# A change to a kernel

A Trainium2 kernel in raw Bass. Each change is traced through the code before it is run; then its result is given, and at the end why.

## The inputs

From the reference program:

~~~python
kernel_name = 'mk_pixart_resid_d1_seqx_r4_c5c29e'
~~~

The reference program's inputs, by name, type and shape:

~~~text
x: float32 [8, 256, 512]
ctx_2048: float32 [8, 256, 512]
itok_B_779_1933: int32 [8]
L0_ffn_gate_w: float32 [512, 8]
L0_ffn_w1: float32 [8, 512, 2048]
L0_ffn_b1: float32 [8, 2048]
L0_ffn_w2: float32 [8, 2048, 512]
L0_ffn_b2: float32 [8, 512]
L0_ffn_wd: float32 [8, 512, 32]
L0_ffn_wu: float32 [8, 32, 512]
L0_ffn_sw1: float32 [512, 2048]
L0_ffn_sb1: float32 [2048]
L0_ffn_sw2: float32 [2048, 512]
L0_ffn_sb2: float32 [512]
L0_ffn_swd: float32 [512, 32]
L0_ffn_swu: float32 [32, 512]
~~~

## The kernel

This version passes the check below. Parts that the changes do not touch are left out, as marked.

~~~python
from contextlib import ExitStack
import concourse.bass as bass
from concourse import mybir
import numpy as np
F32 = mybir.dt.float32
BF16 = mybir.dt.bfloat16
I32 = mybir.dt.int32
ALU = mybir.AluOpType
ACT = mybir.ActivationFunctionType
X_AXIS = mybir.AxisListType.X
P = 128
B, C, L = 8, 256, 512
T, D = B * C, L
HEADS, HD = 8, 32
GROUPS = T // P
GH = P // HD
QT = L // P
SCALE = 1.0 / (64 ** 0.5 * float(np.log(20)))
EPS = 1e-5
E, TOPK, RANK = 8, 2, 32
F = 4 * D
CAP = int(T * 1.25 / E)
SLOTS = TOPK * CAP
CH = SLOTS // P
KB, FB = D // P, F // P
PASS = 256
GPP = PASS // P
# ... lines 28 to 31 left out
        self.sem, self.step, self.value = sem, step, 0
    def now(self):
        return self, self.value
class Queue:
    def __init__(self):
        self.items, self.passed = [], {}
    def wait(self, *marks):
        for signal, value in marks:
            if self.passed.get(signal, 0) < value:
                self.passed[signal] = value
                self.items.append((None, signal.sem, value, None))
    def do(self, instruction, *args, done=None, **kwargs):
        self.items.append((instruction, args, kwargs, done))
        if done is not None:
            done.value += done.step
            return done.now()
    def issue(self, engine):
        for instruction, a, b, done in self.items:
# ... lines 50 to 55 left out
def build(nc, x, ctx_in, itok, gate_w, w1, b1, w2, b2, wd, wu, sw1, sb1, sw2, sb2, swd, swu, out):
    stack = ExitStack()
    with stack:
        def sb(name, shape, dt):
            return stack.enter_context(nc.sbuf_tensor(name, shape, dt))
        def signal(name, step=1):
            return Signal(stack.enter_context(nc.semaphore(name)), step)
        def dma_signal(name):
            return signal(name, 16)
        pe, act, dve, pool, sp = Queue(), Queue(), Queue(), Queue(), Queue()
        mm, tr = nc.tensor.matmul, nc.tensor.transpose
        dv, ac, gp = nc.vector, nc.scalar, nc.gpsimd
# ... lines 68 to 71 left out
        w1h, w1l = sb("w1h", [P, KB, F], BF16), sb("w1l", [P, KB, F], BF16)
        w2h, w2l = sb("w2h", [P, FB, D], BF16), sb("w2l", [P, FB, D], BF16)
# ... lines 74 to 77 left out
        hh, hl = (hidden[:, k * FB * SLOTS:(k + 1) * FB * SLOTS].rearrange("p (f n) -> p f n", n=SLOTS) for k in range(2))
        hf = [sb(f"hf{i}", [P, SLOTS], F32) for i in range(2)]
# ... lines 80 to 84 left out
        before = sb("before", [P, P], BF16)
# ... lines 86 to 88 left out
        sb1rows, sb1cols = sb("sb1rows", [FB, P], F32), sb("sb1cols", [P, FB], F32)
# ... lines 90 to 109 left out
        NX, NS = 4, 4
        xin = [at(f"xin{i}", [P, L], F32, 4) for i in range(NX)]
        cin = [at(f"cin{i}", [P, L], F32, 4) for i in range(2)]
        xn = at("xn", [P, L], F32, 4)
        routing_start = offset[0]
        QS = [at(f"QS{i}", [P, GH, L], BF16, 2) for i in range(NS)]
        KS = [at(f"KS{i}", [P, GH, L], BF16, 2) for i in range(NS)]
        VT = [at(f"VT{i}", [P, 2, QT, P], BF16, 2) for i in range(2)]
        prob = [at(f"prob{i}", [P, L], F32, 4) for i in range(3)]
        shh, shl = (hidden[:, k * FB * PASS:(k + 1) * FB * PASS].rearrange("p (f n) -> p f n", n=PASS) for k in range(2))
        NPH = 8
        spare = hidden[:, 2 * FB * PASS:2 * FB * PASS + 2 * NPH * L].rearrange("p (n l) -> p n l", l=L)
        ph = [spare[:, i, :] for i in range(NPH)]
# ... lines 123 to 126 left out
        rden = at("rden", [P, L], F32, 4)
# ... lines 128 to 130 left out
        stat = at("stat", [P, 2, 6], F32, 4)
        mv = at("mv", [P, 2, 4], F32, 4)
# ... lines 133 to 136 left out
        NST = 3
        stage = [at(f"stage{i}", [P, 2048], F32, 4) for i in range(NST)]
        xg = at("xg", [P, CH, 2 * D], BF16, 2)
        eth = [at(f"eth{i}", [P, KB, SLOTS], BF16, 2) for i in range(2)]
        etl = [at(f"etl{i}", [P, KB, SLOTS], BF16, 2) for i in range(2)]
        PB = stack.enter_context(nc.psum_tensor("banks", [P, 8, 512], F32))
        def bank(i):
            return PB[:, i, :]
        s_const = signal("s_const")
        s_pool = signal("s_pool")
        s_dve = signal("s_dve")
        s_act = signal("s_act")
        s_small = dma_signal("s_small")
        def fill(view, value):
            pool.do(gp.memset, view, value, done=s_pool)
            pool.wait(s_pool.now())
        small = []
        small.append(sp.do(nc.sync.dma_start, scale_i[:, :], itok.rearrange("(a b) -> a b", a=1).partition_broadcast(P).rearrange("p a b -> p (a b)"), done=s_small))
        small.append(sp.do(nc.sync.dma_start, gate[:, :, :], gate_w.rearrange("(k p) e -> p k e", p=P), done=s_small))
        small.append(sp.do(nc.sync.dma_start, b1rows[:, :], b1.rearrange("e (c p) -> (e c) p", p=P), done=s_small))
        small.append(sp.do(nc.sync.dma_start, sb1rows[:, :], sb1.rearrange("(c p) -> c p", p=P), done=s_small))
        small.append(sp.do(nc.sync.dma_start, b2f[0:E, :], b2, done=s_small))
        small.append(sp.do(nc.sync.dma_start, b2f[E:E + 1, :], sb2.rearrange("(a d) -> a d", a=1), done=s_small))
        loaded_small = small[-1]
        fill(ident[:, :], 0.0)
        pool.do(gp.affine_select, out=ident[:, :], in_=ident[:, :], compare_op=ALU.not_equal, fill=1.0,
                base=0, pattern=[[-1, P]], channel_multiplier=1, done=s_pool)
        pool.wait(s_pool.now())
        pool.do(gp.tensor_copy, identb[:, :], ident[:, :], done=s_const)
        fill(before[:, :], 0.0)
        pool.do(gp.affine_select, out=before[:, :], in_=before[:, :], compare_op=ALU.is_ge, fill=1.0,
# ... lines 168 to 175 left out
        for i in range(NS):
            fill(KS[i][96:P, :, :], 1.0)
        constants = s_pool.now()
        for queue in (dve, pe, act):
            queue.wait(s_const.now(), constants)
        s_scale = signal("s_scale")
        dve.wait(loaded_small)
        m = dve.do(dv.tensor_copy, scale_f[:, :], scale_i[:, :], done=s_dve)
        act.wait(m)
        m = act.do(ac.activation, scales[:, :], scale_f[:, :], ACT.Ln, done=s_act)
        dve.wait(m)
        m_scale = dve.do(dv.tensor_scalar, scales[:, :], scales[:, :], SCALE, None, ALU.mult, done=s_scale)
        act.wait(m_scale)
        def step(*args, **kwargs):
# ... lines 190 to 195 stand in the diff
        m_b2 = step(dv.tensor_tensor, b2parts[:, 2, :], b2f[:, :], b2parts[:, 1, :], ALU.subtract)
        s_bias = signal("s_bias")
        s_biasc = signal("s_biasc")
        pe.wait(loaded_small)
        pe.do(tr, bank(3)[:, 0:P], b1rows[:, :], ident[:, :])
        m = pe.do(tr, bank(3)[:, P:P + FB], sb1rows[:, :], ident[0:FB, 0:FB], done=s_bias)
        dve.wait(m)
        dve.do(dv.tensor_copy, b1cols[:, :], bank(3)[:, 0:P], done=s_biasc)
        m_biascols = dve.do(dv.tensor_copy, sb1cols[:, :], bank(3)[:, P:P + FB], done=s_biasc)
        act.wait(m_biascols)
        s_x = [dma_signal(f"s_x{i}") for i in range(NX)]
        s_c = [dma_signal(f"s_c{i}") for i in range(2)]
        s_rstd = signal("s_rstd")
        s_split = signal("s_split")
# ... lines 210 to 215 stand in the diff
        s_out = signal("s_out")
        s_x1st = [dma_signal(f"s_x1st{i}") for i in range(2)]
        s_x2, s_x2r = signal("s_x2hi"), signal("s_x2lo")
        s_x2st = [dma_signal(f"s_x2st{i}") for i in range(2)]
        s_x2t, s_x2tc = signal("s_x2t"), signal("s_x2tc")
        s_gate, s_logit, s_xt = signal("s_gate"), signal("s_logit"), signal("s_xt")
        x_loaded, c_loaded, split_done, khi_done, stacked, vt_done = {}, {}, {}, {}, {}, {}
# ... lines 223 to 237 stand in the diff
                sp.wait(x2_done[g - NX], x1_stored[g - NX])
            x_loaded[g] = sp.do(nc.sync.dma_start, xin[g % NX][:, :], x_rows[rows, :], done=s_x[g % NX])
            if g >= 2:
                sp.wait(split_done[g - 2], khi_done[g - 2])
            c_loaded[g] = sp.do(nc.sync.dma_start, cin[g % 2][:, :], ctx_rows[rows, :], done=s_c[g % 2])
        def prepare(g):
            s, part = g % NS, split[g % 2]
            if g >= 2:
                dve.wait(stacked[g - 2])
# ... lines 247 to 269 stand in the diff
            for k in range(2):
                for t in range(QT):
                    at_ = (k * QT + t) * P
                    pe.do(tr, view[:, at_:at_ + P], split[g % 2][:, 2 + k, t * P:t * P + P], identb[:, :],
                          done=s_vt if (k, t) == (1, QT - 1) else None)
            vt_done[g] = s_vt.now()
            act.wait(vt_done[g])
            if g >= 2:
                act.wait(pv_done[g - 2])
            bank_free[b] = act.do(ac.activation, VT[g % 2][:, :, :, :].rearrange("p a t c -> p (a t c)"), view[:, :],
                                  ACT.Copy, done=s_vtc)
            vtc_done[g] = bank_free[b]
        pv_done, vtc_done = {}, {}
        def score_max(g, i, b):
            h, t = divmod(i, QT)
            s = g % NS
            pe.wait(stacked[g], bank_free[b])
            m = pe.do(mm, bank(b), QS[s][0:96, h, t * P:t * P + P], KS[s][0:96, h, :], start=True, stop=True, done=s_S)
            dve.wait(m)
            bank_free[b] = dve.do(dv.reduce_max, rowmax[g % 2][:, i:i + 1], bank(b), X_AXIS, done=s_max)
        def max_rows(g, b):
# ... lines 291 to 295 left out
            step(dv.tensor_scalar, MS[:, :, 0], mx, -1.0, None, ALU.mult)
            m = dve.do(dv.scalar_tensor_tensor, MS[:, :, 1], mx, -1.0, MS[:, :, 0], ALU.mult, ALU.subtract, done=s_ms)
            pe.wait(m, bank_free[b])
            for t in range(QT):
                for h in range(GH):
                    last = (t, h) == (QT - 1, GH - 1)
                    pe.do(mm, bank(b)[HD * h:HD * h + HD, t * P:t * P + P], MS[:, h * QT + t, :], identb[:, :],
                          start=True, stop=True, done=s_mrow if last else None)
            mrow_done[g] = s_mrow.now()
            act.wait(mrow_done[g])
            for h in range(GH):
                act.do(ac.activation, QS[s][96:P, h, :], bank(b)[HD * h:HD * h + HD, :], ACT.Copy, done=s_mrowc)
            bank_free[b] = s_mrowc.now()
            mrowc_done[g] = bank_free[b]
        mrowc_done = {}
        tick = {"st": 0}
        ph_mark, pl_mark, ph_read = {}, {}, {}
        def exponentials(g, i, b):
            t, h = divmod(i, GH)
            s, n = g % NS, tick["st"]
            tick["st"] += 1
            pe.wait(stacked[g], mrowc_done[g], bank_free[b])
            m = pe.do(mm, bank(b), KS[s][:, h, t * P:t * P + P], QS[s][:, h, :], start=True, stop=True, done=s_ST)
            act.wait(m)
            if n >= 3:
                act.wait(ph_mark[n - 3], pl_mark[n - 3])
# ... lines 322 to 331 stand in the diff
            if i == GH * QT - 1:
                st_done[g] = s_ST.now()
# ... lines 334 to 340 stand in the diff
            opened = set()
            for k, (b, part, src) in enumerate(work):
                for h in range(GH):
                    cols = slice(HD * h, HD * h + HD)
                    lhsT = ones[:, 0:HD] if part is None else v[:, part, t, cols]
                    last = (k, h) == (len(work) - 1, GH - 1)
                    pe.do(mm, bank(b)[cols, :], lhsT, src[(n0 + h) % NPH],
                          start=t == 0 and b not in opened, stop=t == QT - 1 and k >= 3, done=s_pv if last else None)
                opened.add(b)
            for h in range(GH):
                ph_read[n0 + h] = s_pv.now()
            if t == QT - 1:
# ... lines 353 to 382 stand in the diff
            x2 = x2s[g % 2]
            pe.wait(x2_done[g], bank_free[b])
            for k in range(KB):
                pe.do(tr, bank(b)[:, k * P:k * P + P], x2[:, k * P:k * P + P], ident[:, :], done=s_x2t if k == KB - 1 else None)
            x2t_done[g] = s_x2t.now()
            act.wait(x2t_done[g])
            if g:
                act.wait(xt_ready[g - 1], gate_done[g - 1])
            m = act.do(ac.activation, x2t[:, :, :].rearrange("p k t -> p (k t)"), bank(b), ACT.Copy, done=s_x2tc)
            pe.wait(m)
            for k in range(KB):
                pe.do(mm, bank(b)[:, 0:E], x2t[:, k, :], gate[:, k, :], start=k == 0, stop=k == KB - 1,
                      done=s_gate if k == KB - 1 else None)
            gate_done[g] = s_gate.now()
            hi, lo = xth[p % 2][:, :, col:col + P], xtl[p % 2][:, :, col:col + P]
            dve.wait(m)
            if p >= 2:
                dve.wait(pass_up_done[p - 2])
            step(dv.tensor_copy, hi, x2t[:, :, :])
            xt_ready[g] = dve.do(dv.tensor_tensor, lo, x2t[:, :, :], hi, ALU.subtract, done=s_xt)
            dve.wait(gate_done[g])
# ... lines 404 to 409 stand in the diff
        gelu_mark, h_split, low_done, y_stored = {}, {}, {}, {}
        low_read = {}
        last_down = [constants]
        w1_ready, w2_ready, wd_ready, wu_ready = {}, {}, {}, {}
        def rank_features(x_hi, x_lo, halves, units):
            n = count["rank"]
            count["rank"] += 1
            b0 = units[count["up"] % len(units)]
            count["up"] += 1
            pe.wait(wd_ready["now"], *[bank_free[b0 + j] for j in range(len(halves))])
            for j, (c0, w) in enumerate(halves):
                k = 0
                for weights, data in ((wdh, x_hi), (wdh, x_lo), (wdl, x_hi)):
                    for kb in range(KB):
                        k += 1
                        pe.do(mm, bank(b0 + j)[0:WIDE, 0:w], weights[:, kb, :], data[:, kb, c0:c0 + w],
                              start=k == 1, stop=k == 3 * KB, done=s_up if (j, k) == (len(halves) - 1, 3 * KB) else None)
            act.wait(s_up.now())
            w, total = halves[0][1], sum(w for _, w in halves)
            if n:
                act.wait(low_done[n - 1])
            m = act.do(ac.activation, lowf[:, 0:total].rearrange("p (j w) -> p j w", w=w), PB[0:WIDE, b0:b0 + len(halves), 0:w],
                       ACT.Gelu, done=s_gelu)
            for j in range(len(halves)):
                bank_free[b0 + j] = m
            o = low[n % 2]
            dve.wait(m)
            if n >= 2:
                dve.wait(low_read[n - 2])
# ... lines 439 to 445 stand in the diff
            pe.wait(w1_ready["now"][fb // 4], *[bank_free[b0 + j] for j in range(len(halves))])
            f0 = fb * P
            k = 0
            for weights, data in ((w1h, x_hi), (w1h, x_lo), (w1l, x_hi)):
                for kb in range(KB):
                    k += 1
                    for j, (c0, w) in enumerate(halves):
                        pe.do(mm, bank(b0 + j)[:, 0:w], weights[:, kb, f0:f0 + P], data[:, kb, c0:c0 + w],
# ... lines 454 to 469 stand in the diff
            count["down"] += 1
            b = ybanks[n % len(ybanks)]
            cols = slice(c * P, c * P + P)
            pe.wait(bank_free[b], low_done[rank_n], wu_ready["now"])
            pe.do(mm, bank(b), low[rank_n % 2][:, cols], wus[:, :], start=True, stop=False)
            for fb in range(FB):
                pe.wait(h_split[first_up + fb], w2_ready["now"][fb // 4])
                for k, (a, w) in enumerate(((hh, w2h), (hh, w2l), (hl, w2h))):
# ... lines 478 to 485 stand in the diff
        s_stage = [dma_signal(f"s_stage{i}") for i in range(NST)]
        s_wd, s_wu = dma_signal("s_wd"), dma_signal("s_wu")
        s_rankb = dma_signal("s_rankb")
# ... lines 489 to 495 stand in the diff
            sp.wait(*stage_free.get(i, []))
# ... lines 497 to 514 stand in the diff
            dve.wait(m, written_over)
            for j in range(3):
                step(dv.tensor_copy, wdh[:, :, j * RANK:(j + 1) * RANK], wdf[:, :, :])
            for j in range(3):
                step(dv.tensor_tensor, wdl[:, :, j * RANK:(j + 1) * RANK], wdf[:, :, :], wdh[:, :, j * RANK:(j + 1) * RANK], ALU.subtract)
            stage_free["wd"] = [s_dve.now()]
            wd_ready["now"] = s_dve.now()
        def rank_up_weights(w, bias_row, written_over):
            sp.wait(written_over, m_b2, *stage_free.get("wu", []))
            for j in range(3):
                sp.do(nc.sync.dma_start, wuf[j * RANK:(j + 1) * RANK, :], w, done=s_wu)
            wu_loaded = s_wu.now()
            for j in range(3):
                sp.do(nc.sync.dma_start, wus[96 + j:97 + j, :], b2parts[bias_row:bias_row + 1, j, :], done=s_rankb)
            dve.wait(wu_loaded, written_over)
            step(dv.tensor_copy, wus[0:WIDE, :], wuf[:, :])
            m = step(dv.tensor_tensor, wus[64:96, :], wuf[64:96, :], wus[64:96, :], ALU.subtract)
            stage_free["wu"] = [m]
            dve.wait(s_rankb.now())
            wu_ready["now"] = m
            pe.wait(s_rankb.now())
# ... lines 536 to 546 stand in the diff
            yield
        added = {}
        def store_shared(p, c):
            def store(n, b):
                y = yout[n % 3]
                m = act.do(ac.activation, y[:, :], bank(b), ACT.Copy, scale=0.2, done=s_y)
                rows = slice((p * GPP + c) * P, (p * GPP + c) * P + P)
                pool.wait(m, x1_stored[p * GPP + c])
                return m, pool.do(gp.dma_start, out[rows, :], y[:, :], accum_op=ALU.add, done=s_yst[n % 3])
            return store
        FFN_BANKS = [6, 7]
        pass_state = {}
        def shared_up(p):
            hi, lo = xth[p % 2], xtl[p % 2]
            pe.wait(*[xt_ready[p * GPP + i] for i in range(GPP)])
            halves = [(0, PASS)]
            r = rank_features(hi, lo, halves, FFN_BANKS)
# ... lines 564 to 570 stand in the diff
            first, r = pass_state[p]
            for c in range(GPP):
# ... lines 573 to 608 stand in the diff
            for _ in main:
                owed += ratio
                while owed >= 1:
                    owed -= 1
                    next(other, None)
            for _ in other:
                pass
        PV_BANKS = [(4, 5), (2, 3)]
# ... lines 617 to 624 stand in the diff
            up = shared_up(p) if p >= 0 else iter(())
            down = shared_down(p) if p >= 0 else iter(())
            if p == 0:
                for _ in weights:
                    pass
            together(without_exponentials(w) if w <= LAST else iter(()), up, 17 / 16)
            together(with_exponentials(w) if w < LAST else iter(()), down, 1)
        offset[0] = routing_start
        probs = at("probs", [P, GROUPS, E], F32, 4)
        key = at("key", [P, GROUPS, E], F32, 4)
        onehot = at("onehot", [P, GROUPS, TOPK, E], F32, 4)
        onehotb = at("onehotb", [P, GROUPS, TOPK * E], BF16, 2)
        earlier = at("earlier", [P, GROUPS, TOPK * E], BF16, 2)
        chosen = at("chosen", [P, GROUPS, TOPK * E], F32, 4)
        rank_of_e = at("rank_of_e", [P, E], F32, 4)
        first_slot = at("first_slot", [P, E], F32, 4)
        red = at("red", [P, GROUPS], F32, 4)
        rsum = at("rsum", [P, GROUPS], F32, 4)
        weight = at("weight", [P, GROUPS, TOPK], F32, 4)
        place = at("place", [P, GROUPS, TOPK], F32, 4)
        place0 = at("place0", [P, GROUPS, TOPK], F32, 4)
        keep = at("keep", [P, GROUPS, TOPK], F32, 4)
        slot_of = at("slot_of", [P, GROUPS, TOPK], I32, 4)
        entry = at("entry", [P, GROUPS, TOPK, 2], I32, 4)
        empty = at("empty", [P, E * CH, 2], I32, 4)
        zrows = at("zrows", [P, 2 * D], BF16, 2)
        attention_over = [s_pv.now(), s_ST.now(), s_x2t.now(), s_logit.now(), s_xt.now(), s_out.now(),
                          s_x2r.now(), s_ph.now(), s_pl.now(), s_mrowc.now(), s_gate.now()]
        attention_over += [s.now() for s in s_x1st + s_x2st + s_stack]
        pool.wait(*attention_over)
        s_iota = signal("s_iota")
        s_fill = dma_signal("s_fill")
        pool.do(gp.iota, rank_of_e[:, :], pattern=[[-1, E]], base=E, channel_multiplier=0,
                allow_small_or_imprecise_dtypes=True, done=s_iota)
        pool.do(gp.iota, first_slot[:, :], pattern=[[SLOTS, E]], base=0, channel_multiplier=0,
                allow_small_or_imprecise_dtypes=True, done=s_iota)
        pool.do(gp.memset, empty[:, :, 1], 0, done=s_iota)
        pool.do(gp.iota, empty[:, :, 0], pattern=[[0, E * CH]], base=T, channel_multiplier=1, done=s_iota)
        for k in range(TOPK):
            pool.do(gp.iota, entry[:, :, k, 0], pattern=[[P, GROUPS]], base=0, channel_multiplier=1, done=s_iota)
        pool.do(gp.memset, zrows[:, :], 0.0, done=s_iota)
        iotas = s_iota.now()
        sp.wait(iotas)
        sp.do(nc.sync.dma_start, table.rearrange("(e p c) two -> p e (c two)", p=P, c=CH),
              empty[:, :, :].rearrange("p (e c) two -> p e (c two)", e=E), done=s_fill)
        sp.do(nc.sync.dma_start, xn_rows[T:T + P, :], zrows[:, :], done=s_fill)
        sp.do(nc.sync.dma_start, out[T:T + P, :], zrows[:, :].bitcast(F32), done=s_fill)
        filled = s_fill.now()
        def wide(ap):
            return ap.unsqueeze(2).to_broadcast([P, GROUPS, E])
        def over_groups(ap):
            return ap.unsqueeze(1).to_broadcast([P, GROUPS, E])
# ... lines 677 to 679 left out
        m = step(dv.tensor_tensor, probs[:, :, :], lg, wide(red[:, :]), ALU.subtract)
        act.wait(m)
        m = act.do(ac.activation, probs[:, :, :], probs[:, :, :], ACT.Exp, done=s_act)
        dve.wait(m)
        step(dv.tensor_reduce, rsum[:, :], probs[:, :, :], X_AXIS, ALU.add)
        step(dv.reciprocal, rsum[:, :], rsum[:, :])
# ... lines 686 to 699 left out
        pe.wait(s_dve.now(), bank_free[7])
# ... lines 701 to 708 left out
        bank_free[7] = s_dve.now()
# ... lines 710 to 717 left out
        step(dv.tensor_scalar, slot_of[:, :, 1], place[:, :, 1], float(CAP), None, ALU.add)
# ... lines 719 to 721 left out
        for g in range(GROUPS):
            for k in range(TOPK):
                pool.do(gp.indirect_dma_start, out=table, out_offset=bass.IndirectOffsetOnAxis(ap=slot_of[:, g, k:k + 1], axis=0),
                        in_=entry[:, g, k, :], in_offset=None, bounds_check=E * SLOTS - 1, oob_is_err=False, done=s_scatter)
        s_table = dma_signal("s_table")
        sp.wait(s_scatter.now())
        m_slots = sp.do(nc.sync.dma_start, slots[:, :, :, :].rearrange("p e c two -> p e (c two)"),
                        table.rearrange("(e p c) two -> p e (c two)", p=P, c=CH), done=s_table)
        s_gather = dma_signal("s_gather")
        s_et, s_etc_h, s_etc_l = signal("s_et"), signal("s_etc_h"), signal("s_etc_l")
        HALVES = [(0, CAP), (CAP, CAP)]
        E_UNITS, E_YBANKS, E_TR = [0, 2], [4, 5], [6, 7]
        attention_over += [s_up.now(), m_slots, s_dve.now()]
        rows_stored = [s.now() for s in s_x2st]
        for queue in (pe, act, dve, pool, sp):
            queue.wait(*attention_over)
        expert_x, et_read = {}, {}
        def gather(e):
# ... lines 740 to 742 left out
            for c in range(CH):
                pool.do(gp.indirect_dma_start, out=xg[:, c, :], out_offset=None, in_=xn_rows,
# ... lines 745 to 748 left out
        def transpose_slots(e):
# ... lines 750 to 753 left out
            for c in range(CH):
                b = E_TR[c % 2]
                pe.wait(bank_free[b])
                view = bank(b).bitcast(BF16)
# ... lines 758 to 760 left out
                dst = slice(c * P, c * P + P)
                src = view.rearrange("p (a k t) -> p a k t", a=2, k=KB)
                act.wait(m)
                mh = act.do(ac.activation, eth[e % 2][:, :, dst], src[:, 0], ACT.Copy, done=s_etc_h)
                act.wait(mh)
                ml = act.do(ac.activation, etl[e % 2][:, :, dst], src[:, 1], ACT.Copy, done=s_etc_l)
                bank_free[b] = ml
            et_mark[e] = s_et.now()
            expert_x[e] = [s_etc_h.now(), s_etc_l.now()]
        def store_expert(e, c):
            def store(n, b):
                y = yout[n % 3]
                act.wait(m_slots)
                m = act.do(ac.activation, y[:, :], bank(b), ACT.Copy, scale=slots[:, e, c, 1:2].bitcast(F32), done=s_y)
                pool.wait(m, filled, *[s.now() for s in s_yst])
                return m, pool.do(gp.indirect_dma_start, out=out, out_offset=bass.IndirectOffsetOnAxis(ap=slots[:, e, c, 0:1], axis=0),
                                  in_=y[:, :], in_offset=None, bounds_check=T + P - 1, oob_is_err=True, compute_op=ALU.add,
                                  done=s_yst[n % 3])
# ... lines 779 to 785 stand in the diff
            w1_ready["now"] = w1_ready["next"]
            pe.wait(*expert_x[e])
            hi, lo = eth[e % 2], etl[e % 2]
            w2_free = last_down[0]
            r = rank_features(hi, lo, HALVES, E_UNITS)
            rank_up_weights(wu[e], e, w2_free)
            if e + 1 < E:
                gather(e + 1)
            first = count["up"]
# ... lines 795 to 808 stand in the diff
                    rank_down_weights(wd[e + 1], w1_free)
                if c == 2 and e + 1 < E:
                    transpose_slots(e + 1)
            low_read[r] = last_down[0]
        sp.wait(*[s.now() for s in s_yst + s_x1st + s_x2st + [s_fill, s_scatter]])
        block = stack.enter_context(nc.Block())
        @block.sync
        def _(engine):
            sp.issue(engine)
        @block.gpsimd
        def _(engine):
            pool.issue(engine)
        @block.scalar
        def _(engine):
            act.issue(engine)
        @block.vector
        def _(engine):
            dve.issue(engine)
        @block.tensor
        def _(engine):
# ... lines 829 to 831 left out
def kernel(**inputs):
    import concourse.bacc as bacc
    from concourse.bass_utils import run_bass_kernel_spmd
    nc = bacc.Bacc("TRN2", target_bir_lowering=False, num_devices=1, dynamic_dma_scratch_size=8192)
    arrays, args = {}, []
    for name in _INPUTS:
        a = np.ascontiguousarray(inputs[name])
        arrays[f"in_{name}"] = a
        args.append(nc.dram_tensor(f"in_{name}", a.shape, mybir.dt.from_np(a.dtype), kind="ExternalInput").ap())
    out = nc.dram_tensor("out_rows", (T + P, D), F32, kind="ExternalOutput").ap()
    build(nc, *args, out)
    r = run_bass_kernel_spmd(nc, [arrays], core_ids=[0])
    return r.results[0]["out_rows"][:T].reshape(B, C, L)
~~~

## The check

Each version is built for the chip and then run in the instruction-level simulator with its race detector on. The run must end, and the outputs must be finite and agree with the reference within bounds. A version can fail by a data race, a semaphore race, a deadlock, NaN or inf, wrong values, a read of memory that it has not written, or a refusal by the build. The simulator fills memory that was never written with NaN and refuses most reads of bytes that still belong to an earlier tile.

## Change 1, to the kernel above

~~~diff
--- before.py
+++ after.py
@@ -190,6 +190,13 @@
             mark = dve.do(*args, done=s_dve, **kwargs)
             dve.wait(mark)
             return mark
+        def chain():
+            last = []
+            def link(*args, done=s_dve, **kwargs):
+                dve.wait(*last)
+                last[:] = [dve.do(*args, done=done, **kwargs)]
+                return last[0]
+            return link
         step(dv.tensor_copy, b2parts[:, 0, :], b2f[:, :])
         step(dv.tensor_tensor, b2f[:, :], b2f[:, :], b2parts[:, 0, :], ALU.subtract)
         step(dv.tensor_copy, b2parts[:, 1, :], b2f[:, :])
@@ -210,6 +217,7 @@
         s_khi = signal("s_khi")
         s_stack = [dma_signal(f"s_stack{i}") for i in range(NS)]
         s_vt, s_vtc = signal("s_vt"), signal("s_vtc")
+        s_phv = signal("s_phv")
         s_S, s_max = signal("s_S"), signal("s_max")
         s_ms, s_mrow, s_mrowc = signal("s_ms"), signal("s_mrow"), signal("s_mrowc")
         s_ST, s_exp, s_ph, s_pl, s_pv = (signal(n) for n in ("s_ST", "s_exp", "s_ph", "s_pl", "s_pv"))
@@ -223,15 +231,19 @@
         s_released, st_done, mrow_done, out_done, x1_stored, x2_stored = {}, {}, {}, {}, {}, {}
         xt_ready = {}
         bank_free = {i: m_biascols for i in range(8)}
-        def layer_norm(src, dst, k, src_marks):
-            dve.wait(*src_marks)
-            step(dv.bn_stats, stat[:, k, :], src)
-            step(dv.bn_aggr, mv[:, k, 0:2], stat[:, k, :])
-            m = step(dv.tensor_scalar, mv[:, k, 2:3], mv[:, k, 1:2], EPS, None, ALU.add)
+        def layer_norm(src, dst, k, link):
+            link(dv.bn_stats, stat[:, k, :], src)
+            yield
+            link(dv.bn_aggr, mv[:, k, 0:2], stat[:, k, :])
+            yield
+            m = link(dv.tensor_scalar, mv[:, k, 2:3], mv[:, k, 1:2], EPS, None, ALU.add)
             pool.wait(m)
             m = pool.do(gp.tensor_tensor, mv[:, k, 3:4], mv[:, k, 2:3], half[:, :], ALU.pow, done=s_rstd)
+            yield
+            yield
             dve.wait(m)
-            return step(dv.tensor_scalar, dst, src, mv[:, k, 0:1], mv[:, k, 3:4], ALU.subtract, ALU.mult)
+            link(dv.tensor_scalar, dst, src, mv[:, k, 0:1], mv[:, k, 3:4], ALU.subtract, ALU.mult)
+            yield
         def load_group(g):
             rows = slice(P * g, P * g + P)
             if g >= NX:
@@ -247,23 +259,31 @@
                 act.wait(stacked[g - 2])
                 act.wait(vt_done[g - 2])
                 dve.wait(vt_done[g - 2])
-            layer_norm(xin[g % NX][:, :], xn[:, :], 0, [x_loaded[g]])
-            step(dv.tensor_copy, part[:, 0, :], xn[:, :])
-            dve.do(dv.tensor_tensor, part[:, 1, :], xn[:, :], part[:, 0, :], ALU.subtract, done=s_split)
+            link = chain()
+            dve.wait(x_loaded[g])
+            if g:
+                dve.wait(split_done[g - 1])
+            yield from layer_norm(xin[g % NX][:, :], xn[:, :], 0, link)
+            link(dv.tensor_copy, part[:, 0, :], xn[:, :])
             act.wait(c_loaded[g])
             khi_done[g] = act.do(ac.activation, part[:, 2, :], cin[g % 2][:, :], ACT.Copy, done=s_khi)
+            yield
+            link(dv.tensor_tensor, part[:, 1, :], xn[:, :], part[:, 0, :], ALU.subtract, done=s_split)
+            yield
             dve.wait(khi_done[g], c_loaded[g])
             split_done[g] = dve.do(dv.tensor_tensor, part[:, 3, :], cin[g % 2][:, :], part[:, 2, :],
                                    ALU.subtract, done=s_split)
+            yield
             if g >= NS:
                 sp.wait(st_done[g - NS])
             sp.wait(split_done[g], khi_done[g])
-            for h in range(GH):
-                rows = slice(HD * h, HD * h + HD)
-                for dst, parts in ((QS[s], (0, 1, 0)), (KS[s], (2, 2, 3))):
-                    for k, which in enumerate(parts):
+            for dst, parts in ((QS[s], (0, 1, 0)), (KS[s], (2, 2, 3))):
+                for k, which in enumerate(parts):
+                    for h in range(GH):
+                        rows = slice(HD * h, HD * h + HD)
                         sp.do(nc.sync.dma_start, dst[HD * k:HD * k + HD, h, :], part[rows, which, :], done=s_stack[s])
             stacked[g] = s_stack[s].now()
+            yield
         def transpose_values(g, b):
             pe.wait(split_done[g], khi_done[g], bank_free[b])
             view = bank(b).bitcast(BF16)
@@ -322,10 +342,14 @@
             m = act.do(ac.activation, prob[n % 3][:, :], bank(b), ACT.Exp, scale=scales[:, g // 2:g // 2 + 1], done=s_exp)
             bank_free[b] = m
             if n >= NPH:
-                act.wait(ph_read[n - NPH])
+                (dve if n % 2 else act).wait(ph_read[n - NPH])
                 pool.wait(ph_read[n - NPH])
-            act.wait(m)
-            ph_mark[n] = act.do(ac.activation, ph[n % NPH], prob[n % 3][:, :], ACT.Copy, done=s_ph)
+            if n % 2:
+                dve.wait(m)
+                ph_mark[n] = dve.do(dv.tensor_copy, ph[n % NPH], prob[n % 3][:, :], done=s_phv)
+            else:
+                act.wait(m)
+                ph_mark[n] = act.do(ac.activation, ph[n % NPH], prob[n % 3][:, :], ACT.Copy, done=s_ph)
             pool.wait(ph_mark[n], m)
             pl_mark[n] = pool.do(gp.tensor_tensor, pl[n % NPH], prob[n % 3][:, :], ph[n % NPH],
                                  ALU.subtract, done=s_pl)
@@ -334,7 +358,7 @@
         def weighted_values(g, t, b_out, b_sum):
             n0 = g * GH * QT + t * GH
             v = VT[g % 2]
-            pe.wait(vtc_done[g], ph_mark[n0 + GH - 1], pl_mark[n0 + GH - 1])
+            pe.wait(vtc_done[g], ph_mark[n0 + GH - 2], ph_mark[n0 + GH - 1], pl_mark[n0 + GH - 1])
             if t == 0:
                 pe.wait(bank_free[b_out], bank_free[b_sum])
             work = [(b_sum, None, ph), (b_out, 0, ph), (b_out, 1, ph), (b_sum, None, pl), (b_out, 0, pl)]
@@ -353,30 +377,36 @@
                 pv_done[g] = s_pv.now()
         def finish_attention(g, b_out, b_sum):
             rows = slice(P * g, P * g + P)
+            link = chain()
             dve.wait(pv_done[g])
-            step(dv.reciprocal, rden[:, :], bank(b_sum))
+            if g:
+                dve.wait(out_done[g - 1])
+            for q in range(QT):
+                cols = slice(q * P, q * P + P)
+                link(dv.reciprocal, rden[:, cols], bank(b_sum)[:, cols])
+                yield
             bank_free[b_sum] = s_dve.now()
             o = xin[g % NX]
-            step(dv.tensor_tensor, rden[:, :], bank(b_out), rden[:, :], ALU.mult)
-            bank_free[b_out] = s_dve.now()
-            out_done[g] = dve.do(dv.tensor_tensor, o[:, :], o[:, :], rden[:, :], ALU.add, done=s_out)
+            bank_free[b_out] = link(dv.tensor_tensor, rden[:, :], bank(b_out), rden[:, :], ALU.mult)
+            yield
+            out_done[g] = link(dv.tensor_tensor, o[:, :], o[:, :], rden[:, :], ALU.add, done=s_out)
             sp.wait(out_done[g])
             x1_stored[g] = sp.do(nc.sync.dma_start, out[rows, :], o[:, :], done=s_x1st[g % 2])
+            yield
             x2 = x2s[g % 2]
             if g >= 2:
                 dve.wait(x2t_done[g - 2])
-            m = layer_norm(o[:, :], x2[:, :], 1, [out_done[g]])
-            x2_done[g] = m
+            yield from layer_norm(o[:, :], x2[:, :], 1, link)
+            x2_done[g] = s_dve.now()
             if g >= 2:
-                act.wait(x2_stored[g - 2])
                 dve.wait(x2_stored[g - 2])
             r = x2r[g % 2]
-            act.wait(m)
-            m = act.do(ac.activation, r[:, 0, :], x2[:, :], ACT.Copy, done=s_x2)
-            dve.wait(m)
-            m = dve.do(dv.tensor_tensor, r[:, 1, :], x2[:, :], r[:, 0, :], ALU.subtract, done=s_x2r)
+            link(dv.tensor_copy, r[:, 0, :], x2[:, :])
+            yield
+            m = link(dv.tensor_tensor, r[:, 1, :], x2[:, :], r[:, 0, :], ALU.subtract, done=s_x2r)
             sp.wait(m)
             x2_stored[g] = sp.do(nc.sync.dma_start, xn_rows[rows, :], r[:, :, :].rearrange("p a d -> p (a d)"), done=s_x2st[g % 2])
+            yield
         x2t_done, x2_done = {}, {}
         def transpose_tokens(g, b):
             p, col = g // GPP, (g % GPP) * P
@@ -404,6 +434,7 @@
             bank_free[b] = dve.do(dv.tensor_copy, logits[:, g, :], bank(b)[:, 0:E], done=s_logit)
         gate_done, pass_up_done = {}, {}
         s_up, s_gelu, s_hh, s_hl = signal("s_up"), signal("s_gelu"), signal("s_hh"), signal("s_hl")
+        s_hha, s_hlp = signal("s_hha"), signal("s_hlp")
         s_down, s_y = signal("s_down"), signal("s_y")
         s_yst = [dma_signal(f"s_yst{i}") for i in range(3)]
         count = {"up": 0, "down": 0, "rank": 0}
@@ -439,7 +470,7 @@
             step(dv.tensor_copy, o[0:WIDE, 0:total], lowf[:, 0:total])
             low_done[n] = step(dv.tensor_tensor, o[HD:2 * HD, 0:total], lowf[HD:2 * HD, 0:total], o[HD:2 * HD, 0:total], ALU.subtract)
             return n
-        def up_block(x_hi, x_lo, halves, fb, units, bias, hh, hl):
+        def up_block(x_hi, x_lo, halves, fb, units, bias, hh, hl, shared=False):
             n = count["up"]
             count["up"] += 1
             b0 = units[n % len(units)]
@@ -454,16 +485,25 @@
                               start=k == 1, stop=k == 3 * KB, done=s_up if (j, k) == (len(halves) - 1, 3 * KB) else None)
             act.wait(s_up.now())
             w, total = halves[0][1], sum(w for _, w in halves)
-            if n - 2 in h_split:
-                act.wait(h_split[n - 2])
-            m = act.do(ac.activation, hf[n % 2][:, 0:total].rearrange("p (j w) -> p j w", w=w),
+            ring = 4 if total <= SLOTS // 2 else 2
+            if n - ring in h_split:
+                act.wait(h_split[n - ring])
+            h_out = hf[n % 2][:, (n % ring) // 2 * total:][:, 0:total]
+            m = act.do(ac.activation, h_out.rearrange("p (j w) -> p j w", w=w),
                        PB[:, b0:b0 + len(halves), 0:w], ACT.Gelu, bias=bias, done=s_gelu)
             for j in range(len(halves)):
                 bank_free[b0 + j] = m
-            dve.wait(m, last_down[0])
-            dve.wait(dve.do(dv.tensor_copy, hh[:, fb, 0:total], hf[n % 2][:, 0:total], done=s_hh))
-            h_split[n] = dve.do(dv.tensor_tensor, hl[:, fb, 0:total], hf[n % 2][:, 0:total], hh[:, fb, 0:total],
-                                ALU.subtract, done=s_hl)
+            if shared:
+                act.wait(m, last_down[0])
+                m = act.do(ac.activation, hh[:, fb, 0:total], h_out, ACT.Copy, done=s_hha)
+                pool.wait(m, last_down[0])
+                h_split[n] = pool.do(gp.tensor_tensor, hl[:, fb, 0:total], h_out, hh[:, fb, 0:total],
+                                     ALU.subtract, done=s_hlp)
+            else:
+                dve.wait(m, last_down[0])
+                dve.wait(dve.do(dv.tensor_copy, hh[:, fb, 0:total], h_out, done=s_hh))
+                h_split[n] = dve.do(dv.tensor_tensor, hl[:, fb, 0:total], h_out, hh[:, fb, 0:total],
+                                    ALU.subtract, done=s_hl)
             return n
         def down_chunk(c, first_up, rank_n, ybanks, store, hh, hl):
             n = count["down"]
@@ -478,8 +518,9 @@
                     last = (fb, k) == (FB - 1, 2)
                     pe.do(mm, bank(b), a[:, fb, cols], w[:, fb, :], start=False, stop=last, done=s_down if last else None)
                 yield
-            last_down[0] = s_down.now()
-            act.wait(last_down[0])
+            last_down[0] = down = s_down.now()
+            yield
+            act.wait(down)
             if n >= 3:
                 act.wait(y_stored[n - 3])
             bank_free[b], y_stored[n] = store(n, b)
@@ -489,7 +530,7 @@
         s_whi, s_wlo = signal("s_whi"), signal("s_wlo")
         count["stage"] = 0
         stage_free = {}
-        def split_weights(stages, src, dst_hi, dst_lo, written_over):
+        def load_weights(stages, src, dst_hi, dst_lo, written_over):
             n = count["stage"]
             count["stage"] += 1
             i = n % len(stages)
@@ -497,18 +538,20 @@
             a, w = src.shape[1], src.shape[2]
             buf = stages[i].rearrange("p (a w) -> p a w", w=w)
             m = sp.do(nc.sync.dma_start, buf, src, done=s_stage[i])
-            act.wait(m, written_over)
-            hi = act.do(ac.activation, dst_hi, buf, ACT.Copy, done=s_whi)
-            dve.wait(m, hi, written_over)
-            lo = dve.do(dv.tensor_tensor, dst_lo, buf, dst_hi, ALU.subtract, done=s_wlo)
-            stage_free[i] = [hi, lo]
-            return lo
+            def split_them():
+                act.wait(m, *written_over)
+                hi = act.do(ac.activation, dst_hi, buf, ACT.Copy, done=s_whi)
+                dve.wait(m, hi, *written_over)
+                lo = dve.do(dv.tensor_tensor, dst_lo, buf, dst_hi, ALU.subtract, done=s_wlo)
+                stage_free[i] = [hi, lo]
+                return lo
+            return split_them
         def w1_quarter(stages, w, q, written_over):
             cols = slice(q * 512, q * 512 + 512)
-            return split_weights(stages, w.rearrange("(k p) f -> p k f", p=P)[:, :, cols], w1h[:, :, cols], w1l[:, :, cols], written_over)
+            return load_weights(stages, w.rearrange("(k p) f -> p k f", p=P)[:, :, cols], w1h[:, :, cols], w1l[:, :, cols], written_over)
         def w2_quarter(stages, w, q, written_over):
             rows = slice(q * 4, q * 4 + 4)
-            return split_weights(stages, w.rearrange("(k p) d -> p k d", p=P)[:, rows, :], w2h[:, rows, :], w2l[:, rows, :], written_over)
+            return load_weights(stages, w.rearrange("(k p) d -> p k d", p=P)[:, rows, :], w2h[:, rows, :], w2l[:, rows, :], written_over)
         def rank_down_weights(w, written_over):
             sp.wait(written_over, *stage_free.get("wd", []))
             m = sp.do(nc.sync.dma_start, wdf[:, :, :], w.rearrange("(k p) r -> p k r", p=P), done=s_wd)
@@ -536,11 +579,14 @@
         hstage = [hidden[:, k * FB * PASS:(k + 1) * FB * PASS].bitcast(F32) for k in range(2)]
         def shared_weights():
             w1_ready["now"], w2_ready["now"] = [], []
-            for q in range(4):
-                w1_ready["now"].append(w1_quarter(hstage, sw1, q, constants))
-                yield
-            for q in range(4):
-                w2_ready["now"].append(w2_quarter(hstage, sw2, q, constants))
+            quarters = [(w1_quarter, sw1, q, w1_ready) for q in range(4)] + [(w2_quarter, sw2, q, w2_ready) for q in range(4)]
+            loads = [f(hstage, w, q, [constants]) for f, w, q, _ in quarters[:2]]
+            yield
+            for k, quarter in enumerate(quarters):
+                quarter[3]["now"].append(loads[k]())
+                if k + 2 < len(quarters):
+                    f, w, q, _ = quarters[k + 2]
+                    loads.append(f(hstage, w, q, [constants]))
                 yield
             rank_down_weights(swd, constants)
             rank_up_weights(swu, E, constants)
@@ -564,7 +610,7 @@
             pass_state[p] = (count["up"], r)
             yield
             for fb in range(FB):
-                up_block(hi, lo, halves, fb, FFN_BANKS, sb1cols[:, fb:fb + 1], shh, shl)
+                up_block(hi, lo, halves, fb, FFN_BANKS, sb1cols[:, fb:fb + 1], shh, shl, shared=True)
                 yield
             pass_up_done[p] = s_up.now()
         def shared_down(p):
@@ -573,36 +619,47 @@
                 yield from down_chunk(c, first, r, FFN_BANKS, store_shared(p, c), shh, shl)
             low_read[r] = last_down[0]
         def without_exponentials(w):
-            if w >= 1:
-                finish_attention(2 * w - 1, *PV_BANKS[1])
-            for g in (2 * w + 2, 2 * w + 3):
-                if g < GROUPS:
-                    load_group(g)
+            side = finish_attention(2 * w - 1, *PV_BANKS[1]) if w >= 1 else iter(())
             for k, g in enumerate((2 * w, 2 * w + 1)):
                 if g < GROUPS:
-                    transpose_values(g, 3)
+                    transpose_values(g, 3 if k else 6)
                 for i in range(GH * QT):
                     if g < GROUPS:
                         score_max(g, i, i % 2)
-                    if i == 4 and w >= 1:
-                        transpose_tokens(g - 2, 2)
+                    next(side, None)
+                    if k == 0 and i == 15:
+                        for _ in side:
+                            pass
+                        for n in (2 * w + 2, 2 * w + 3):
+                            if n < GROUPS:
+                                load_group(n)
+                    if (k, i) in ((0, 4), (1, 4)) and w >= 1:
+                        transpose_tokens(g - 2, 2 if k else 7)
                     if i % 2:
                         yield
                 if g < GROUPS:
                     max_rows(g, 3)
         def with_exponentials(w):
             for k, g in enumerate((2 * w, 2 * w + 1)):
+                side = []
+                if k == 1:
+                    side.append(finish_attention(g - 1, *PV_BANKS[0]))
+                if g + 2 < GROUPS:
+                    side.append(prepare(g + 2))
                 for i in range(GH * QT):
                     exponentials(g, i, i % 2)
                     if i % GH == GH - 1 and i >= 2 * GH - 1:
                         weighted_values(g, i // GH - 1, *PV_BANKS[k])
-                    if i == 2 and k == 1:
-                        finish_attention(g - 1, *PV_BANKS[0])
-                    if i == 8 and g + 2 < GROUPS:
-                        prepare(g + 2)
-                    if i == 12:
+                    if i >= 1:
+                        for _ in range(1 + k):
+                            while side and next(side[0], "over") == "over":
+                                side.pop(0)
+                    if i % 4 == 3:
                         next(weights, None)
                     yield
+                for rest in side:
+                    for _ in rest:
+                        pass
                 weighted_values(g, QT - 1, *PV_BANKS[k])
         def together(main, other, ratio):
             owed = 0.0
@@ -617,8 +674,10 @@
         weights = shared_weights()
         load_group(0)
         load_group(1)
-        prepare(0)
-        prepare(1)
+        for g in range(2):
+            for _ in prepare(g):
+                pass
+        next(weights)
         LAST = GROUPS // 2
         for w in range(LAST + 2):
             p = w - 2
@@ -779,7 +838,20 @@
             return store
         gather(0)
         stage_free.clear()
-        w1_ready["next"] = [w1_quarter([s[:, :] for s in stage], w1[0], q, s_up.now()) for q in range(4)]
+        stages = [s[:, :] for s in stage]
+        order = [(e, f, w[e], q) for e in range(E) for f, w in ((w1_quarter, w1), (w2_quarter, w2)) for q in range(4)]
+        LEAD = NST - 1
+        pending = []
+        def next_quarter(written_over):
+            while len(pending) < len(order) and len(pending) <= quarter_at[0] + LEAD:
+                _, f, w, q = order[len(pending)]
+                pending.append(f(stages, w, q, []))
+            quarter_at[0] += 1
+            act.wait(written_over)
+            dve.wait(written_over)
+            return pending[quarter_at[0] - 1]()
+        quarter_at = [0]
+        w1_ready["next"] = [next_quarter(s_up.now()) for q in range(4)]
         rank_down_weights(wd[0], s_up.now())
         transpose_slots(0)
         for e in range(E):
@@ -795,14 +867,14 @@
             w2_ready["now"] = []
             for fb in range(FB):
                 if fb % 4 == 0:
-                    w2_ready["now"].append(w2_quarter([s[:, :] for s in stage], w2[e], fb // 4, w2_free))
+                    w2_ready["now"].append(next_quarter(w2_free))
                 up_block(hi, lo, HALVES, fb, E_UNITS, b1cols[:, e * FB + fb:e * FB + fb + 1], hh, hl)
             et_read[e] = s_up.now()
             w1_free = s_up.now()
             w1_ready["next"] = []
             for c in range(CH):
                 if c < 4 and e + 1 < E:
-                    w1_ready["next"].append(w1_quarter([s[:, :] for s in stage], w1[e + 1], c, w1_free))
+                    w1_ready["next"].append(next_quarter(w1_free))
                 for _ in down_chunk(c, first, r, E_YBANKS, store_expert(e, c), hh, hl):
                     pass
                 if c == 1 and e + 1 < E:
~~~

### Trace

1. Hunks in order.
- `chain()`: DVE ops wait for their predecessor's mark just before the next link, not at once.
- `s_phv`: new semaphore.
- `layer_norm`, `prepare`: become generators over `stat`, `mv`, `xn`, `split`; the stack DMAs are reordered.
- `exponentials`: odd `n` write `ph` on DVE; `weighted_values` waits one mark more.
- `finish_attention`: a generator; the reciprocal runs in four column pieces; the `r` high part moves from ACT to DVE.
- `s_hha`, `s_hlp`; `up_block`: the shared form splits on ACT and Pool, with a ring of 4 pieces in `hf`.
- `down_chunk`: one extra yield before the evacuation.
- `load_weights`: the load is separated from the split; `shared_weights` loads two ahead.
- `without_exponentials`: banks 6 and 7 for some transposes, `load_group` later; `with_exponentials`: side generators.
- Start-up: `prepare` is drained twice, then `next(weights)`.
- Expert phase: `next_quarter` with `LEAD = 2` over three stages.

2. Deadlock in general. Each `Queue.wait` takes a mark returned by an already emitted instruction, so every wait points backward in one emission order. Interleaved generators keep that. A cycle would need a wait on a mark not yet emitted, which would be a missing dictionary key while the program is built. The keys therefore need checking, in steps 5 and 6.

3. `chain`. `link` does `dve.wait(*last)`, then the op. In `prepare`: bn_stats, bn_aggr, add, (Pool pow), normalise, copy to `part[:,0]`, subtract to `part[:,1]`; each waits for the one before. Does `split_done[g]` cover `part[:,0]`, whose mark is on `s_dve`? The `part[:,1]` link waits for that mark before running, and its `s_split` increment is counted in `split_done[g]`; closed. Could the next group overwrite `xn` or `mv[:,0]` too early? `dve.wait(split_done[g - 1])` orders it. Pool writes `mv[:,k,3:4]` after waiting for the new add, which follows the previous normalise; `dve.wait(m)` orders the read of it.

4. `finish_attention`. `rden` is rewritten only after `out_done[g - 1]`, the last op to read it. The four reciprocals precede `bank_free[b_sum] = s_dve.now()`; foreign steps may have raised the value meanwhile, which only makes the mark later. `x2_done[g] = s_dve.now()` is likewise at or after the normalise. The ACT write of `r[:,0]` is gone together with `act.wait(x2_stored[g - 2])`; the DVE writer keeps `dve.wait(x2_stored[g - 2])`. The subtract is linked after the copy, and SP waits for its mark.

5. Indices with w=3. `side` is finish(5) on banks 2,3. Its yields are 4+1+1+5+1+1=13, and 16 calls come before the drain at i=15. Transposed values of group 6 use bank 6, not bank 3, whose sum is still unread; `max_rows(6, 3)` runs after the drain, with `bank_free[3]` updated. Tokens of group 4 use bank 7 at (0,4); finish(4) was drained in with_exponentials(2). Tokens of group 5 use bank 2 at (1,4), after the drain. `load_group(8)` and `(9)` need `x2_done[4]`, `x2_done[5]`, `split_done[6]`, `split_done[7]`, all set. finish(5) needs `x2t_done[3]`, set at (1,4) of w=2; finish(6) in with(3) needs `x2t_done[4]`, set. First trip w=0: `side` is empty, groups 2 and 3 load. Last, w=LAST=8: finish(15) drains, tokens 14 and 15 follow; no key is missing.

6. with_exponentials, k=1: `side` holds finish(6) and prepare(9). The `while` advances only the first and pops it when it is over, so they never interleave; 30 calls suffice. `prepare(9)` needs `stacked[7]`, `vt_done[7]`, `st_done[5]`: all earlier. PV banks: k=0 uses (4,5), read by finish(6) while k=1 accumulates in (2,3). The next user of (4,5) starts at with(4), after the drain.

7. Banks 6 and 7 are also FFN banks. Does `transpose_values(g, 6)` land inside an open FFN accumulation? Up blocks are emitted whole between yields, and each waits for and updates `bank_free`. Of the FFN code only `down_chunk` keeps a bank open over yields; it runs beside with_exponentials, which touches banks 0-5, and `together` drains it with `for _ in other`. The new yield sits before the evacuation, but the same generator evacuates before its next chunk. Closed for collisions.

8. `exponentials`. n=7 (odd): DVE waits for Exp, then writes `ph[7]`; n=15 has DVE wait for `ph_read[7]` first. Pool waits for `ph_mark[n]`. `prob[n % 3]` is reused after ACT waits for `ph_mark[n-3]` and `pl_mark[n-3]`. `weighted_values` has n0 a multiple of 4: n0+2 is ACT's last, n0+3 is DVE's last, and both are waited for. `attention_over` lacks `s_phv`, but it holds `s_pl`, and every Pool subtract waited for its DVE copy.

9. `up_block`. CAP=320, SLOTS=640, so shared total 256 gives ring 4 and expert total 640 gives ring 2. Shared pieces start at column 0 or 256 and end by 512, within 640. Rank calls also consume `count["up"]`: with rank at N, blocks are N+1..N+16 and the next rank is N+17. Block N+21 looks for N+17, which has no mark; its piece was last used by N+13. ACT had already waited for N+16 at block N+20, and Pool's `s_hlp` counts earlier splits too. At the change to experts with rank at M, the first block M+1 waits for M-1, and the same counter covers M-2 and the other pieces. Closed. Pool operands are SBUF, so its lack of PSUM access does not matter.

10. `shh` and `shl` overlay `hstage`. Formerly DVE wrote them after its own low splits; now ACT and Pool write them. Is the last DVE read of staging ordered before ACT's first write? `w1_ready["now"][0]` alone covers only the first quarter. However, `weights` is exhausted before p=0, and `rank_down_weights` puts DVE steps after all eight splits. `pe.wait(wd_ready["now"], ...)` needs the last of those, then `s_up` gates ACT's rank Gelu, and Pool follows ACT. This rests on DVE finishing in order; the Trainium skill states that VectorE's queue is strict FIFO and that after every DVE op the next does not start until the pipe empties, with an exception pointing to unheld ops. A read in an old split completing after several waited-for `step` ops is not possible that way. Closed, though the thinnest link.

11. `shared_weights`: loads 0 and 1 go to stages 0 and 1; after `loads[k]()` sets `stage_free[k % 2]`, load k+2 waits for it. Eight advances per w over w=0 and 1 exceed the need.

12. `next_quarter`. Call q emits loads through q+2; load q+2 reuses the stage of q-1, whose split was emitted in call q-1 and set `stage_free`. The index starts at 8, so stages rotate 2,0,1 consistently. `order` is w1[e] then w2[e], matching four calls in the up loop and four at c=0..3; 4+8·4+7·4=64 calls, the list's length. The destination hazard moves to `act.wait(written_over)` and `dve.wait(written_over)` before the split; SP writes only staging. SP's first loads follow its `attention_over` wait.

13. Store semaphores. x1 store 2w follows the SP wait for `x1_stored[2w-2]` in `load_group`, still emitted earlier wherever it was before; `x2_stored[g-2]` still precedes store g through DVE. No buffer is added, so no space sum is needed; three semaphores are small against the 256 on the core, of which some are reserved.

14. Weighing. Bank, ring, key and stage checks all close. The riskiest new access is ACT's and Pool's write of `shh`/`shl` over weight staging, closed by `pe.wait(wd_ready["now"], ...)` followed by `act.wait(s_up.now())`. The forecast is that the version passes, with a race there as the main alternative.

Verdict before the run: it passes the check (chance of passing: 84 in 100).

### Result

The version failed with a semaphore race.

~~~text
SemaphoreRace: Pool (I-2199) waits for semaphore $136 s_x1st1 >= 112, which can be met by SP (I-687) (incremented it to 112) and also by SP (I-695) (incremented it to 128): on hardware the wait may pass after either.
~~~

## Trying a fix

Signal `s_x1st1` counts the x1 stores of odd groups by 16: group 13 raises it to 112 (I-687), group 15 to 128 (I-695). Pool's wait for 112 is `pool.wait(m, x1_stored[p * GPP + c])` with p=6, c=1, emitted at w=8 after `finish_attention(15)`. SP issues store 15 on `out_done[15]` alone. `load_group` waits for x1 stores only up to group 11, so early increments of 15 can stand in for late ones of 13. The dropped `act.wait(x2_stored[g - 2])` is the likely trigger: at g=15 it put Pool's wait, through the ACT mark `m`, behind x2 store 13. Step 13 trusted `load_group`, which ends at group 15. One cure is that store g follows completion of store g-2. A wait on SP supplies this for both parities and every waiter.

~~~diff
--- before.py
+++ after.py
@@ -392,4 +392,6 @@
             out_done[g] = link(dv.tensor_tensor, o[:, :], o[:, :], rden[:, :], ALU.add, done=s_out)
             sp.wait(out_done[g])
+            if g >= 2:
+                sp.wait(x1_stored[g - 2])
             x1_stored[g] = sp.do(nc.sync.dma_start, out[rows, :], o[:, :], done=s_x1st[g % 2])
             yield
~~~

Store 15 is now issued only after SP has seen 112, so its increments come after all those that Pool's wait counts. The even signal gets the same order. Groups finish in ascending order, so the key `x1_stored[g - 2]` exists and the wait points backward; no cycle arises. No buffer or semaphore is added. The x2 stores already have such an order through DVE. The remaining risk is a second fault in the experts or the interleaved generators, hidden by this one. Chance of passing: 83 in 100.

The patched version passed the check.

The run confirms that with store g held behind store g-2 the race is gone and no second fault shows; the patched version was not run on a chip. It does not test which dropped wait set the race off. This cures the fault at its source. For groups 2 to 13 `load_group` already gave the order, so the new wait matters only at 14 and 15, where SP gives up having both stores of one parity in flight. One semaphore per group, in the `s_x1st` list, would serve too.

## Why change 1 failed

The deciding rule behind the message is that, on a semaphore that DMAs raise, an increment that a wait does not count must come after that wait or after the increments it counts, unless the waiting engine already knows those. The Trainium skill's DMA page agrees that two DMAs in flight on one semaphore can meet the earlier wait early.

Likely protection before: `finish_attention(15)` was emitted whole, so ACT and DVE waited for x2 store 13 before pass 6's splits. SP issues that store after x1 store 13, an order that the race detector seems to have counted. Besides ACT's `m`, Pool could learn of it through DVE's `h_split`, PE and ACT. The change cut this second path too: it moves the shared splits off DVE and emits DVE's wait only at the twelfth `side` call, after pass 6's rank ops.

By that page a chip could be harmed: Pool's accumulate may meet an unlanded store.

The trace in hindsight. Step 13 failed: "store 2w follows the SP wait for `x1_stored[2w-2]` in `load_group`, still emitted earlier wherever it was before". For stores 14 and 15 no such wait for store 12 or 13 existed. Step 5 tried the last trip for missing keys only, and misplaced tokens 14, which at w=8 are emitted at (0,4), before the drain of `finish_attention(15)`; that slip is harmless. Step 13 did not try the last trip, and Pool's wait in `store_shared` was not set against the two-way semaphore.

Step 4 saw `act.wait(x2_stored[g - 2])` go and asked only who now writes `r`, not which engines downstream had relied on ACT's knowledge. Step 9 likewise checked the `hf` ring and missed that moving the splits cut the DVE-to-PE link. Step 2's check for deadlock said nothing about ambiguous waits. The printed yields of `finish_attention`, counted for w=8 against `rank_features`, would have shown that DVE's wait now comes too late. The count of 64 quarters in step 12 holds.

To carry over. When a change removes or delays a wait, or moves work to another engine, follow each shared DMA semaphore through its last trips, where no further load waits for it. For every wait on it, find the chain that proves the earlier DMA done before the next increment, that orders the next increment after the wait, or that tells the waiting engine of the earlier DMA before it waits.
